# A change to a kernel

A Trainium2 kernel in Tile for eight cores. Each change is traced through the code before it is run; then its result is given, and at the end why.

## The inputs

From the reference program:

~~~python
kernel_name = 'mk_xattn_ffn_d1_seqx_r4_3042fd'
~~~

The reference program's inputs, by name, type and shape, before any split over the cores:

~~~text
x: bfloat16 [4, 512, 512]
ctx_2048: bfloat16 [4, 512, 512]
L0_ffn_Wr: bfloat16 [512, 8]
L0_ffn_Wg: bfloat16 [8, 512, 512]
L0_ffn_Wu: bfloat16 [8, 512, 512]
L0_ffn_Wd: bfloat16 [8, 512, 512]
~~~

## The kernel

This version passes the check below.

~~~python
from concourse import mybir, bass
from concourse.libnrt import (
    TRN2_NUM_CORES_PER_NODE,
    PhysicalAddress,
    get_dma_mask_from_physical,
    logical_to_physical_core_id,
)
from concourse.masks import make_identity
F = mybir.dt.float32
B = mybir.dt.bfloat16
U32 = mybir.dt.uint32
I32 = mybir.dt.int32
A = mybir.AluOpType
AF = mybir.ActivationFunctionType
X = mybir.AxisListType.X
C1 = 52
KC = 24576.0
def core_rank(phys, node):
    return [logical_to_physical_core_id(c, node, trn_type="TRN2") for c in range(TRN2_NUM_CORES_PER_NODE)].index(phys)
def route(phys, node, rank):
    me = core_rank(phys, node)
    dst = logical_to_physical_core_id(me - me % 8 + rank, node, trn_type="TRN2")
    return PhysicalAddress.from_phys(dst), get_dma_mask_from_physical(phys, dst)
def arms_needed():
    n = TRN2_NUM_CORES_PER_NODE
    maps = [[logical_to_physical_core_id(c, node, trn_type="TRN2") for c in range(n)] for node in range(4)]
    if all(m == maps[0] for m in maps):
        return n
    return 2 * n if maps[0] == maps[2] and maps[1] == maps[3] else 4 * n
def input_shard_spec():
    return {
        "x": (("core_a", "core_b"), "hbm", None),
        "ctx_2048": (("core_a", "core_b"), "hbm", None),
    }
def kernel(tc, ins, outs):
    nc = tc.nc
    out = outs[0]
    groups = [list(range(8))]
    with tc.sbuf_pool(name="sb", bufs=1) as sb, tc.psum_pool(name="ps", bufs=2) as pp:
        every = sb.tile([128, 2, 8, 2, 256], B, name="every")
        cx = [sb.tile([128, 2, n], B, name="cx%d" % n) for n in (512, 528)]
        ident = sb.tile([128, 128], B, name="ident")
        make_identity(nc, ident[:])
        nc.vector.memset(every[:, 0, 1:8].rearrange("p b c d -> p (b c d)").bitcast(F), 0.0)
        nc.gpsimd.memset(every[:, 1, 1:8].rearrange("p b c d -> p (b c d)").bitcast(F), 0.0)
        with tc.collective(replica_groups=groups, shared_outs=[every[:], cx[0][:], cx[1][:]], sems=10) as cc:
            with tc.manual_schedule():
                program(tc, ins, out, sb, pp, cc, every, cx, ident)
def program(tc, ins, out, sb, pp, cc, every, cx, ident):
        nc = tc.nc
        V, S, G, T = nc.vector, nc.scalar, nc.gpsimd, nc.tensor
        POOL = mybir.EngineType.Pool
        def psum(tag, shape, dt=F):
            return pp.tile(shape, dt, name="p" + tag, tag=tag)
        def warm(n, tag="mm"):
            p = psum(tag, [128, 512])
            for i in range(n):
                T.matmul(p[:], zf[:, 0:128], zf[:], start=True, stop=True)
        xb = sb.tile([128, 2, 512], B, name="xb")
        cb = sb.tile([128, 2, 512], B, name="cb")
        wr = sb.tile([128, 4, 9], B, name="wr")
        wg = sb.tile([128, 8, 4, 512], B, name="wg")
        wu = sb.tile([128, 8, 4, 512], B, name="wu")
        wd = sb.tile([128, 8, 4, 512], B, name="wd")
        for n in range(2):
            nc.sync.dma_start(out=cb[:, n], in_=ins["ctx_2048"][0, n * 128:n * 128 + 128])
        nc.sync.dma_start(out=xb[:], in_=ins["x"][0].rearrange("(a p) d -> p a d", p=128))
        nc.sync.dma_start(out=wr[:, :, 0:8], in_=ins["L0_ffn_Wr"][:].rearrange("(k p) e -> p k e", p=128))
        def load_gu(e):
            a = nc.sync.dma_start(out=wg[:, e], in_=ins["L0_ffn_Wg"][e].rearrange("(k p) f -> p k f", p=128))
            nc.sync.dma_start(out=wu[:, e], in_=ins["L0_ffn_Wu"][e].rearrange("(k p) f -> p k f", p=128))
            return a
        load_gu(0)
        load_gu(1)
        S.preload_act_table(AF.Sqrt)
        eps = sb.tile([128, 1], F, name="eps")
        V.memset(eps[:], 1e-5)
        zf = sb.tile([128, 512], B, name="zf")
        V.memset(zf[:], 0.0)
        sc9 = sb.tile([128, 2, 9], F, name="sc9")
        V.memset(sc9[:], 1.0)
        ones = sb.tile([128, 128], B, name="ones")
        G.memset(ones[:], 1.0)
        G.memset(wr[:, :, 8:9], -1.0 / 512)
        um = sb.tile([128, 128], B, name="um")
        G.affine_select(um[:], ones[:], [[1, 128]], A.is_gt, 0.0, base=0, channel_multiplier=-1)
        G.affine_select(um[:], um[:], [[1, 128]], A.not_equal, -128.0, base=0, channel_multiplier=-1)
        iop = sb.tile([128, 64], F, name="iop")
        G.iota(iop[:], [[1, 64]], base=-128, channel_multiplier=0, allow_small_or_imprecise_dtypes=True)
        G.memset(iop[:, C1:64], 4096.0)
        io8 = sb.tile([128, 8], U32, name="io8")
        G.iota(io8[:], [[1, 8]], base=0, channel_multiplier=0)
        sid = sb.tile([128, 1], F, name="sid")
        for h in range(2):
            G.iota(sid[64 * h:64 * h + 64], [[0, 1]], base=-128, channel_multiplier=1, allow_small_or_imprecise_dtypes=True)
            G.affine_select(sid[64 * h:64 * h + 64], sid[64 * h:64 * h + 64], [[0, 1]], A.is_ge, 4096.0,
                            base=C1 - 1, channel_multiplier=-1)
        hT = sb.tile([128, 8, 4, 2, 64], B, name="hT")
        warm(3)
        cam = sb.tile([128, 8], B, name="cam")
        st = sb.tile([128, 2, 6], F, name="st")
        mv = sb.tile([128, 2, 2], F, name="mv")
        nm1 = sb.tile([128, 2], F, name="nm1")
        sd1 = sb.tile([128, 2], F, name="sd1")
        rs1 = sb.tile([128, 2], F, name="rs1")
        xc = sb.tile([128, 2, 512], F, name="xc")
        cmx = sb.tile([8, 1], F, name="cmx")
        cdg = sb.tile([8, 8], B, name="cdg")
        csafe = sb.tile([128, 8], F, name="csafe")
        cs1 = sb.tile([128, 8], F, name="cs1")
        own = sb.tile([128, 1040], B, name="own")
        cdq0 = own[:, 1024:1040].bitcast(F)
        csum = sb.tile([128, 8], F, name="csum")
        xT = sb.tile([128, 4, 2, 128], B, name="xT")
        cmT = psum("g", [8, 128], B)
        cbp = psum("g", [128, 8])
        csp = psum("u", [128, 8])
        pxT = psum("u", [128, 4, 2, 128], B)
        for n in range(2):
            V.tensor_reduce(cam[:, 4 * n:4 * n + 4], cb[:, n].rearrange("p (k c) -> p k c", k=4), X, A.max,
                            apply_absolute_value=True)
        T.transpose(cmT[:], cam[:], ident[:])
        for k in range(4):
            for i in range(2):
                T.transpose(pxT[:, k, i], xb[:, i, k * 128:k * 128 + 128], ident[:])
        S.copy(xT[:], pxT[:])
        V.bn_stats(st[:, 0], xb[:, 0])
        V.tensor_reduce(cmx[:], cmT[:], X, A.max)
        V.bn_aggr(mv[:, 0], st[:, 0])
        V.tensor_scalar(cdg[:], ident[0:8, 0:8], cmx[:], None, A.mult)
        T.matmul(cbp[:], ones[0:8, :], cdg[:], start=True, stop=True)
        V.tensor_scalar(nm1[:, 0:1], mv[:, 0, 0:1], -1.0, None, A.mult)
        G.tensor_scalar(xc[:, 0], xb[:, 0], nm1[:, 0:1], 1.0, A.add, A.mult)
        V.bn_stats(st[:, 1], xb[:, 1])
        V.tensor_scalar(csafe[:], cbp[:], 1e-6, None, A.max)
        V.bn_aggr(mv[:, 1], st[:, 1])
        V.reciprocal(cs1[:], csafe[:])
        V.tensor_scalar(nm1[:, 1:2], mv[:, 1, 0:1], -1.0, None, A.mult)
        G.tensor_scalar(xc[:, 1], xb[:, 1], nm1[:, 1:2], 1.0, A.add, A.mult)
        V.tensor_scalar(cs1[:], cs1[:], 448.0, None, A.mult)
        V.tensor_scalar(cdq0, csafe[:], 1.0 / 448.0, None, A.mult)
        S.activation(sd1[:], mv[:, :, 1], AF.Sqrt, bias=eps[:], scale=1.0)
        V.reciprocal(rs1[:], sd1[:])
        for k in range(4):
            T.matmul(csp[:], ones[:], wr[:, k, 0:8], start=(k == 0), stop=(k == 3))
        warm(12)
        cq = sb.tile([128, 2, 2, 2, 128], F, name="cq")
        ct = sb.tile([128, 2, 512], B, name="ct")
        cd = sb.tile([128, 2, 512], B, name="cd")
        xq = sb.tile([128, 2, 4, 128], F, name="xq")
        xt = sb.tile([128, 2, 512], B, name="xt")
        xd = sb.tile([128, 2, 512], B, name="xd")
        xr = sb.tile([128, 2, 4, 128], B, name="xr")
        xv = sb.tile([128, 2, 4, 128], B, name="xv")
        xam = sb.tile([128, 2, 4], F, name="xam")
        xsafe = sb.tile([128, 2, 4], F, name="xsafe")
        xs1 = sb.tile([128, 2, 4], F, name="xs1")
        co = [own[:, 512 * h:512 * h + 512] for h in range(2)]
        cqf = [cq[:, h].rearrange("p a b c -> p (a b c)") for h in range(2)]
        xqf = [xq[:, h].rearrange("p b c -> p (b c)") for h in range(2)]
        xrf = [xr[:, h].rearrange("p b c -> p (b c)") for h in range(2)]
        rsb = rs1[:].unsqueeze(2).broadcast_to([128, 2, 4])
        def scale_act(o, i, s):
            S.activation(o, i, AF.Copy, scale=s)
        def scale_pool(o, i, s):
            G.tensor_scalar(o, i, s, 1.0, A.mult, A.mult)
        def times17(t, q):
            G.tensor_scalar(t, q, 17.0, 1.0, A.mult, A.mult)
        def absmax(i):
            V.tensor_reduce(xam[:, i], xc[:, i].rearrange("p (k c) -> p k c", k=4), X, A.max, apply_absolute_value=True)
        def rest(d, q, t):
            V.tensor_tensor(d, q, t, A.subtract)
        def join(r, t, d):
            V.tensor_tensor(r, t, d, A.add)
        def floor_ulp(r):
            return V.tensor_scalar(r, r, KC, KC, A.add, A.subtract)
        def cquant(h):
            for n in range(2):
                for kk in range(2):
                    k = 2 * h + kk
                    scale_act(cq[:, h, n, kk], cb[:, n, k * 128:k * 128 + 128], cs1[:, n * 4 + k:n * 4 + k + 1])
        cquant(1)
        times17(ct[:, 1], cqf[1])
        cquant(0)
        times17(ct[:, 0], cqf[0])
        absmax(0)
        absmax(1)
        V.tensor_tensor(xsafe[:], xam[:], rsb, A.mult)
        V.tensor_copy(csum[:], csp[:])
        V.tensor_scalar(xsafe[:], xsafe[:], 1e-4, None, A.max)
        V.reciprocal(xs1[:], xsafe[:])
        V.scalar_tensor_tensor(xs1[:], xs1[:], 448.0, rsb, A.mult, A.mult)
        rest(cd[:, 1], cqf[1], ct[:, 1])
        join(co[1], ct[:, 1], cd[:, 1])
        V.tensor_scalar(sc9[:, :, 0:8].rearrange("p a (k h) -> p a k h", h=2),
                        xsafe[:].unsqueeze(3).broadcast_to([128, 2, 4, 2]), 1.0 / 448.0, None, A.mult)
        floor_ulp(co[1])
        rest(cd[:, 0], cqf[0], ct[:, 0])
        join(co[0], ct[:, 0], cd[:, 0])
        last_round = floor_ulp(co[0])
        for i in range(2):
            for k in range(4):
                scale_act(xq[:, i, k], xc[:, i, k * 128:k * 128 + 128], xs1[:, i, k:k + 1])
            if i == 0:
                S.activation(xt[:, 0], xqf[0], AF.Copy, scale=17.0)
        parts = ((1, slice(512, 1040)), (0, slice(0, 512)))
        for arm in tc.SwitchCoreId([POOL], n=arms_needed()):
            phys = int(arm) % TRN2_NUM_CORES_PER_NODE
            rank = arm.logical % 8
            for n, part in parts:
                for to in (rank ^ 1, rank):
                    pa, mask = route(phys, arm.node_id_4, to)
                    cc.remote_dma(cx[n][:, rank % 2], own[:, part], remote_sem=cc.sems[8 + n], pid=pa.pnc,
                                  routing_id=pa.rid, dma_engine_mask=mask)
        for n, part in parts:
            cc.wait_inc(cc.sems[8 + n], 32, acquire=[cx[n][:]])
        gate = load_gu(2)
        tc.add_manual_dep(gate.ins, last_round.ins.name,
                          mybir.DependencyInfo(mybir.DependencyClass.Sync, mybir.DependencyReason.DATA),
                          reason="the swap goes first")
        for e in range(3, 8):
            load_gu(e)
        for j in range(2):
            for e in range(8):
                nc.sync.dma_start(
                    out=wd[:, e, :, j * 256:(j + 1) * 256],
                    in_=ins["L0_ffn_Wd"][e, :, j * 256:(j + 1) * 256].rearrange("(k p) f -> p k f", p=128))
        cdqk = sb.tile([128, 4, 4], F, name="cdqk")
        mw = sb.tile([128, 4, 4, 9], F, name="mw")
        ms = sb.tile([128, 4, 9], F, name="ms")
        mhl = sb.tile([128, 4, 2, 9], B, name="mhl")
        wqT = sb.tile([128, 4, 4, 128], B, name="wqT")
        xrT = sb.tile([128, 4, 2, 128], B, name="xrT")
        xvT = sb.tile([128, 4, 2, 128], B, name="xvT")
        mp = psum("g", [128, 4, 4, 9])
        KS = (2, 3, 0, 1)
        def cblk(k, n):
            at = (n % 2) * 256 + (k % 2) * 128
            return cx[k // 2][:, n // 2, at:at + 128]
        cps = {}
        def cturn(k, tag):
            cps[k] = psum(tag, [128, 4, 128], B)
            for n in range(4):
                T.transpose(cps[k][:, n], cblk(k, n), ident[:])
        def cevac(k, eng, ns=range(4)):
            if eng is V:
                V.tensor_tensor(wqT[:, k], cps[k][:], cdqk[:, k].unsqueeze(2).broadcast_to([128, 4, 128]), A.mult)
            else:
                for n in ns:
                    scale_act(wqT[:, k, n], cps[k][:, n], cdqk[:, k, n:n + 1])
        def turn(dst, src, i, tag, eng):
            p = psum(tag, [128, 4, 128], B)
            for k in range(4):
                T.transpose(p[:, k], src[:, i, k], ident[:])
            if eng is V:
                V.tensor_copy(dst[:, :, i], p[:])
            else:
                S.copy(dst[:, :, i], p[:])
        def project(k):
            for n in range(4):
                T.matmul(mp[:, k, n], cblk(k, n), wr[:, n], start=True, stop=True)
        aps = [psum("mm", [128, 512]) for i in range(2)]
        def attn(i, ks):
            for k in ks:
                T.matmul(aps[i][:], xvT[:, k, i], wqT[:, k].rearrange("p a b -> p (a b)"), start=False,
                         stop=(k == KS[3]))
        warm(3, "u")
        project(2)
        project(3)
        cturn(2, "tp")
        cturn(3, "tp")
        warm(1, "u")
        project(0)
        project(1)
        times17(xt[:, 1], xqf[1])
        rest(xd[:, 0], xqf[0], xt[:, 0])
        for a in range(2):
            V.tensor_copy(cdqk[:, :, 2 * a:2 * a + 2],
                          cx[1][:, a, 512:528].bitcast(F).rearrange("p (n k) -> p k n", k=4))
        join(xrf[0], xt[:, 0], xd[:, 0])
        rest(xd[:, 1], xqf[1], xt[:, 1])
        floor_ulp(xrf[0])
        join(xrf[1], xt[:, 1], xd[:, 1])
        V.tensor_tensor(mw[:], mp[:], cdqk[:].unsqueeze(3).broadcast_to([128, 4, 4, 9]), A.mult)
        floor_ulp(xrf[1])
        V.tensor_reduce(ms[:], mw[:].rearrange("p k n e -> p k e n"), X, A.add)
        for i in range(2):
            for k in range(4):
                scale_pool(xv[:, i, k], xr[:, i, k], sc9[:, i, 2 * k:2 * k + 1])
        cevac(2, S)
        cevac(3, S)
        for i in range(2):
            T.matmul(aps[i][:], ident[:], xb[:, i], start=True, stop=False)
        rp = psum("g", [128, 2, 9, 9])
        for i in range(2):
            for k in range(4):
                T.matmul(rp[:, i, 8], xT[:, k, i], wr[:, k], start=(k == 0), stop=(k == 3))
        turn(xrT, xr, 0, "u", S)
        V.tensor_copy(mhl[:, :, 0], ms[:])
        cturn(0, "tp")
        V.tensor_tensor(mhl[:, :, 1], ms[:], mhl[:, :, 0], A.subtract)
        turn(xrT, xr, 1, "u", V)
        cturn(1, "tp")
        cevac(0, S, (0, 1))
        turn(xvT, xv, 0, "u", S)
        cevac(0, S, (2, 3))
        for i in range(2):
            for k in range(4):
                T.matmul(rp[:, i, 2 * k:2 * k + 2], xrT[:, k, i], mhl[:, k], start=True, stop=True)
        cevac(1, V)
        attn(0, KS[:1])
        turn(xvT, xv, 1, "u", S)
        attn(0, KS[1:])
        attn(1, KS[:2])
        zs = sb.tile([128, 2, 9, 9], F, name="zs")
        V.tensor_tensor(zs[:], rp[:], sc9[:].unsqueeze(3).broadcast_to([128, 2, 9, 9]), A.mult)
        raw = sb.tile([128, 2, 9], F, name="raw")
        V.tensor_reduce(raw[:], zs[:].rearrange("p a g e -> p a e g"), X, A.add)
        z = sb.tile([128, 2, 8], F, name="z")
        top = sb.tile([128, 2, 8], F, name="top")
        idx = sb.tile([128, 2, 8], U32, name="idx")
        for i in range(2):
            V.scalar_tensor_tensor(z[:, i], csum[:], raw[:, i, 8:9], raw[:, i, 0:8], A.mult, A.add)
        for i in range(2):
            V.max(top[:, i], z[:, i])
        for i in range(2):
            V.max_index(idx[:, i], top[:, i], z[:, i])
        m12 = sb.tile([128, 2, 2, 8], F, name="m12")
        V.tensor_tensor(m12[:], io8[:].unsqueeze(1).unsqueeze(1).broadcast_to([128, 2, 2, 8]),
                        idx[:, :, 0:2].rearrange("p i j -> p j i").unsqueeze(3).broadcast_to([128, 2, 2, 8]), A.is_equal)
        mk = sb.tile([128, 2, 8], B, name="mk")
        V.tensor_tensor(mk[:], m12[:, 0], m12[:, 1], A.add)
        wsl = sb.tile([128, 8], F, name="wsl")
        G.memset(wsl[:], 0.0)
        G.memset(hT[:, :, :, :, C1:64], 0.0)
        most = sb.tile([128, 1], I32, name="most")
        pos = psum("g", [128, 2, 8])
        load = psum("u", [128, 2, 8])
        T.matmul(pos[:], um[:], mk[:], start=True, stop=True)
        T.matmul(load[:], ones[:], mk[:], start=True, stop=True)
        attn(1, KS[2:])
        warm(9, "tp")
        x2 = sb.tile([128, 2, 512], F, name="x2")
        x2n = sb.tile([128, 2, 512], B, name="x2n")
        st2 = sb.tile([128, 2, 6], F, name="st2")
        mv2 = sb.tile([128, 2, 2], F, name="mv2")
        sd2 = sb.tile([128, 2], F, name="sd2")
        rs2 = sb.tile([128, 2], F, name="rs2")
        nm2 = sb.tile([128, 2], F, name="nm2")
        poss = sb.tile([128, 2, 8], F, name="poss")
        def place(pr, at):
            V.tensor_tensor(pm[:, :, 2 * pr:2 * pr + 2], iop[:, 0:C1].unsqueeze(1).unsqueeze(1).broadcast_to([128, 2, 2, C1]),
                            at[:, :, 2 * pr:2 * pr + 2].unsqueeze(3).broadcast_to([128, 2, 2, C1]), A.is_equal)
        pm = sb.tile([128, 2, 8, C1], B, name="pm")
        pt = sb.tile([128, 2, 4, 128], B, name="pt")
        V.bn_stats(st2[:, 0], aps[0][:])
        V.bn_aggr(mv2[:, 0], st2[:, 0])
        place(0, pos)
        V.bn_stats(st2[:, 1], aps[1][:])
        S.copy(x2[:, 0], aps[0][:])
        V.bn_aggr(mv2[:, 1], st2[:, 1])
        S.activation(sd2[:], mv2[:, :, 1], AF.Sqrt, bias=eps[:], scale=1.0)
        S.copy(x2[:, 1], aps[1][:])
        S.preload_act_table(AF.Silu)
        V.tensor_reduce(most[:], load[:].rearrange("p a e -> p (a e)"), X, A.max)
        V.reciprocal(rs2[:], sd2[:])
        V.scalar_tensor_tensor(nm2[:], mv2[:, :, 0], -1.0, rs2[:], A.mult, A.mult)
        def norm(eng, i, c):
            eng.tensor_scalar(x2n[:, i, c], x2[:, i, c], rs2[:, i:i + 1], nm2[:, i:i + 1], A.mult, A.add)
        norm(G, 0, slice(0, 384))
        norm(V, 0, slice(384, 512))
        norm(V, 1, slice(0, 512))
        V.tensor_copy(poss[:], pos[:])
        mrs = []
        for i in range(2):
            mr = sb.tile([128, 4, 2, 64], B, name="mr%d" % i)
            mk3 = mk[:, i].rearrange("p (a b) -> p a b", b=2)
            for h in range(2):
                G.tensor_copy(mr[:, :, h], mk3[:, :, h if i == 0 else 1 - h].unsqueeze(2).broadcast_to([128, 4, 64]))
            mrs.append(mr)
        xg = sb.tile([128, 4, 4, 4, C1], B, name="xg")
        def gather(pr):
            for h in range(2):
                gp = [psum(("tp", "mm")[i], [128, 2, 2, C1]) for i in range(2)]
                for i in range(2):
                    for k in (2 * h, 2 * h + 1):
                        T.matmul(gp[i][:, k % 2], x2n[:, i, k * 128:k * 128 + 128], pm[:, i, 2 * pr:2 * pr + 2],
                                 start=True, stop=True)
                S.copy(xg[:, 2 * h:2 * h + 2, pr, 0:4:3], gp[0][:])
                V.tensor_copy(xg[:, 2 * h:2 * h + 2, pr, 1:3], gp[1][:])
        gap = sb.tile([128, 2], F, name="gap")
        th = sb.tile([128, 2], F, name="th")
        w12 = sb.tile([128, 2, 2], F, name="w12")
        wm = sb.tile([128, 2, 2, 8], F, name="wm")
        wts = sb.tile([128, 2, 8], B, name="wts")
        def route_weights():
            V.tensor_tensor(gap[:], top[:, :, 0], top[:, :, 1], A.subtract)
            V.scalar_tensor_tensor(gap[:], gap[:], 0.5, rs2[:], A.mult, A.mult)
            S.activation(th[:], gap[:], AF.Tanh)
            V.tensor_scalar(w12[:, 0], th[:], 0.5, 0.5, A.mult, A.add)
            V.tensor_scalar(w12[:, 1], th[:], -0.5, 0.5, A.mult, A.add)
            V.tensor_tensor(wm[:], m12[:], w12[:].unsqueeze(3).broadcast_to([128, 2, 2, 8]), A.mult)
            V.tensor_tensor(wts[:], wm[:, 0], wm[:, 1], A.add)
        def slot_weights():
            wsp = psum("mm", [128, 8])
            for e in range(8):
                for h in range(2):
                    i = h if e % 2 == 0 else 1 - h
                    T.matmul(wsp[64 * h:64 * h + C1, e:e + 1], pm[:, i, e], wts[:, i, e:e + 1], start=True, stop=True)
            for h in range(2):
                V.tensor_copy(wsl[64 * h:64 * h + C1], wsp[64 * h:64 * h + C1])
        def return_map(i):
            ptp = psum("mm", [128, 4, 128])
            for q in range(4):
                T.matmul(ptp[:, q], mrs[i][:, q].rearrange("p a b -> p (a b)"), um[:], start=True, stop=True)
            V.tensor_scalar(pt[:, i], ptp[:], sid[:], None, A.is_equal)
        yp = sb.tile([128, 2, 4, 2, 256], B, name="yp")
        def gate_up(e):
            pr, par = e // 2, e % 2
            pg = psum("g", [128, 4, 2 * C1])
            pu = psum("u", [128, 4, 2 * C1])
            for w, p in ((wg, pg), (wu, pu)):
                for f in range(4):
                    for k in range(4):
                        T.matmul(p[:, f], w[:, e, k, f * 128:f * 128 + 128],
                                 xg[:, k, pr, 2 * par:2 * par + 2].rearrange("p a b -> p (a b)"),
                                 start=(k == 0), stop=(k == 3))
            sg = sb.tile([128, 4, 2 * C1], B, name="sg", bufs=2)
            S.activation(sg[:], pg[:], AF.Silu)
            V.tensor_tensor(hT[:, e, :, :, 0:C1], pu[:].rearrange("p f (a b) -> p f a b", a=2),
                            sg[:].rearrange("p f (a b) -> p f a b", a=2), A.mult)
        def down(j, e):
            pr, par = e // 2, e % 2
            if j and e == 7:
                for c, eng in ((0, V), (1, S)):
                    py = psum(("g", "u")[c], [128, 128])
                    for f in range(4):
                        T.matmul(py[:], hT[:, e, f].rearrange("p a b -> p (a b)"),
                                 wd[:, e, f, 256 + c * 128:256 + c * 128 + 128], start=(f == 0), stop=(f == 3))
                    for p, at in ((slice(0, 64), par), (slice(64, 128), 1 - par)):
                        o = yp[p, j, pr, at, c * 128:c * 128 + 128]
                        if c:
                            S.activation(o, py[p], AF.Copy, scale=wsl[p, e:e + 1])
                        else:
                            V.tensor_scalar(o, py[p], wsl[p, e:e + 1], None, A.mult)
                return
            py = psum(("g", "u", "tp")[e % 3], [128, 256])
            for f in range(4):
                T.matmul(py[:], hT[:, e, f].rearrange("p a b -> p (a b)"), wd[:, e, f, j * 256:j * 256 + 256],
                         start=(f == 0), stop=(f == 3))
            for p, at in ((slice(0, 64), par), (slice(64, 128), 1 - par)):
                if e % 2:
                    V.tensor_scalar(yp[p, j, pr, at], py[p], wsl[p, e:e + 1], None, A.mult)
                else:
                    S.activation(yp[p, j, pr, at], py[p], AF.Copy, scale=wsl[p, e:e + 1])
        def combine(j):
            po = [psum("mm", [128, 256]) for i in range(2)]
            for qs in ((0, 1, 2), (3,)):
                for i in range(2):
                    for q in qs:
                        T.matmul(po[i][:], pt[:, i, q], yp[:, j, q, i], start=(q == 0), stop=(q == 3))
            for i in range(2):
                V.tensor_tensor(every[:, j, 0, i], po[i][:], x2[:, i, j * 256:j * 256 + 256], A.add)
        REST = 128 - C1
        def spill():
            iox = sb.tile([128, REST], F, name="iox")
            G.iota(iox[:], [[1, REST]], base=C1 - 128, channel_multiplier=0, allow_small_or_imprecise_dtypes=True)
            sp = sb.tile([128, 16], F, name="spos")
            px = sb.tile([128, REST], B, name="px")
            pxt = sb.tile([128, 128], B, name="pxt")
            xe = sb.tile([128, 4, REST], B, name="xe")
            he = sb.tile([128, 4, REST], B, name="he")
            se = sb.tile([128, 4, REST], B, name="se")
            ye = sb.tile([128, 512], B, name="ye")
            we = sb.tile([128, 1], F, name="we")
            def one(i, e):
                V.tensor_scalar(px[:], iox[:], sp[:, bass.ds(i * 8 + e, 1)], None, A.is_equal)
                tg = psum("tp", [128, 4, REST])
                for k in range(4):
                    T.matmul(tg[:, k], x2n[:, bass.ds(i, 1), k * 128:k * 128 + 128].rearrange("p a c -> p (a c)"),
                             px[:], start=True, stop=True)
                V.tensor_copy(xe[:], tg[:])
                tp = psum("mm", [128, 128], B)
                T.transpose(tp[0:REST], px[:], ident[:])
                V.tensor_copy(pxt[0:REST], tp[0:REST])
                tw = psum("mm", [128, 1])
                T.matmul(tw[0:REST], px[:], wts[:, bass.ds(i, 1), bass.ds(e, 1)].rearrange("p a e -> p (a e)"),
                         start=True, stop=True)
                V.tensor_copy(we[0:REST], tw[0:REST])
                pg = psum("g", [128, 4, REST])
                pu = psum("u", [128, 4, REST])
                for w, p in ((wg, pg), (wu, pu)):
                    for f in range(4):
                        for k in range(4):
                            T.matmul(p[:, f], w[:, bass.ds(e, 1), k, f * 128:f * 128 + 128].rearrange(
                                "p a c -> p (a c)"), xe[:, k], start=(k == 0), stop=(k == 3))
                S.activation(se[:], pg[:], AF.Silu)
                V.tensor_tensor(he[:], pu[:], se[:], A.mult)
                ty = psum("tp", [128, 512])
                for f in range(4):
                    T.matmul(ty[0:REST], he[:, f], wd[:, bass.ds(e, 1), f].rearrange("p a c -> p (a c)"),
                             start=(f == 0), stop=(f == 3))
                S.activation(ye[0:REST], ty[0:REST], AF.Copy, scale=we[0:REST])
                to = psum("mm", [128, 512])
                T.matmul(to[:], pxt[0:REST], ye[0:REST], start=True, stop=True)
                mine = x2[:, bass.ds(i, 1)].rearrange("p a c -> p (a c)")
                V.tensor_tensor(mine, to[:], mine, A.add)
            at = psum("g", [128, 16])
            T.matmul(at[:], um[:], mk[:].rearrange("p a e -> p (a e)"), start=True, stop=True)
            V.tensor_copy(sp[:], at[:])
            cnt = sb.tile([128, 16], I32, name="cnt")
            V.tensor_copy(cnt[:], load[:].rearrange("p a e -> p (a e)"))
            route_weights()
            with tc.For_i(0, 2, 1) as i:
                with tc.For_i(0, 8, 1) as e:
                    count = nc.values_load(cnt[0:1, bass.ds(i * 8 + e, 1)], min_val=0, max_val=128)
                    with tc.If(count > C1):
                        one(i, e)
        gather(0)
        deepest = nc.values_load(most[0:1, 0:1], min_val=0, max_val=128)
        with tc.If(deepest > C1):
            spill()
        for pr in range(1, 4):
            place(pr, poss)
        for e in range(8):
            gate_up(e)
            if e in (0, 2, 4):
                gather(e // 2 + 1)
            elif e == 1:
                route_weights()
            elif e == 5:
                slot_weights()
            elif e > 5:
                return_map(e - 6)
        of = out[:].flatten_outer_dims().rearrange("(r a p) d -> p r a d", r=8, p=128)
        pieces = [(slice(64 * h, 64 * h + 64), a) for a in range(2) for h in range(2)]
        def collect(j):
            for arm in tc.SwitchCoreId([POOL], n=arms_needed()):
                phys = int(arm) % TRN2_NUM_CORES_PER_NODE
                rank = arm.logical % 8
                if rank:
                    pa, mask = route(phys, arm.node_id_4, 0)
                    for n, (h, a) in enumerate(pieces):
                        cc.remote_dma(every[h, j, rank, a], every[h, j, 0, a], remote_sem=cc.sems[4 * j + n], pid=pa.pnc,
                                      routing_id=pa.rid, dma_engine_mask=mask)
                else:
                    cc.wait_entry_barrier(synchronizes=[every[:, j]])
                    n = 0
                    for r in range(1, 8):
                        src = logical_to_physical_core_id(arm.logical + r, arm.node_id_4, trn_type="TRN2")
                        n += bin(get_dma_mask_from_physical(src, phys)).count("1")
                    for m, (h, a) in enumerate(pieces):
                        cc.wait_inc(cc.sems[4 * j + m], n, acquire=[every[h, j, 1:8, a]])
            cols = slice(j * 256, j * 256 + 256)
            nc.sync.dma_start(out=of[:, 0, :, cols], in_=every[:, j, 0])
            for h, a in pieces:
                nc.sync.dma_start(out=of[h, 1:8, a, cols], in_=every[h, j, 1:8, a])
        for e in range(8):
            down(0, e)
        down(1, 0)
        combine(0)
        collect(0)
        for e in range(1, 8):
            down(1, e)
        combine(1)
        collect(1)
~~~

## The check

Each version is built for the chip and then run in the instruction-level simulator with its race detector on. The run must end, and the outputs must be finite and agree with the reference within bounds. A version can fail by a data race, a semaphore race, a deadlock, NaN or inf, wrong values, a read of memory that it has not written, or a refusal by the build. The simulator fills memory that was never written with NaN and refuses most reads of bytes that still belong to an earlier tile. Tile gives a tile its slot at its first write; tiles of one tag take their slots in the order in which the code first writes them, while other ready work may be reordered; a deadlock over slots is found when the kernel is built.

## Change 1, to the kernel above

~~~diff
--- before.py
+++ after.py
@@ -43,7 +43,7 @@
         make_identity(nc, ident[:])
         nc.vector.memset(every[:, 0, 1:8].rearrange("p b c d -> p (b c d)").bitcast(F), 0.0)
         nc.gpsimd.memset(every[:, 1, 1:8].rearrange("p b c d -> p (b c d)").bitcast(F), 0.0)
-        with tc.collective(replica_groups=groups, shared_outs=[every[:], cx[0][:], cx[1][:]], sems=10) as cc:
+        with tc.collective(replica_groups=groups, shared_outs=[every[:], cx[0][:], cx[1][:]], sems=11) as cc:
             with tc.manual_schedule():
                 program(tc, ins, out, sb, pp, cc, every, cx, ident)
 def program(tc, ins, out, sb, pp, cc, every, cx, ident):
@@ -183,6 +183,7 @@
         times17(ct[:, 1], cqf[1])
         cquant(0)
         times17(ct[:, 0], cqf[0])
+        G.tensor_tensor(cd[:, 0], cqf[0], ct[:, 0], A.subtract)
         absmax(0)
         absmax(1)
         V.tensor_tensor(xsafe[:], xam[:], rsb, A.mult)
@@ -190,19 +191,19 @@
         V.tensor_scalar(xsafe[:], xsafe[:], 1e-4, None, A.max)
         V.reciprocal(xs1[:], xsafe[:])
         V.scalar_tensor_tensor(xs1[:], xs1[:], 448.0, rsb, A.mult, A.mult)
+        for i in range(2):
+            for k in range(4):
+                scale_act(xq[:, i, k], xc[:, i, k * 128:k * 128 + 128], xs1[:, i, k:k + 1])
+            if i == 1:
+                S.activation(xt[:, 1], xqf[1], AF.Copy, scale=17.0)
         rest(cd[:, 1], cqf[1], ct[:, 1])
         join(co[1], ct[:, 1], cd[:, 1])
         V.tensor_scalar(sc9[:, :, 0:8].rearrange("p a (k h) -> p a k h", h=2),
                         xsafe[:].unsqueeze(3).broadcast_to([128, 2, 4, 2]), 1.0 / 448.0, None, A.mult)
         floor_ulp(co[1])
-        rest(cd[:, 0], cqf[0], ct[:, 0])
+        V.tensor_scalar(xt[:, 0], xqf[0], 17.0, None, A.mult)
         join(co[0], ct[:, 0], cd[:, 0])
         last_round = floor_ulp(co[0])
-        for i in range(2):
-            for k in range(4):
-                scale_act(xq[:, i, k], xc[:, i, k * 128:k * 128 + 128], xs1[:, i, k:k + 1])
-            if i == 0:
-                S.activation(xt[:, 0], xqf[0], AF.Copy, scale=17.0)
         parts = ((1, slice(512, 1040)), (0, slice(0, 512)))
         for arm in tc.SwitchCoreId([POOL], n=arms_needed()):
             phys = int(arm) % TRN2_NUM_CORES_PER_NODE
@@ -210,10 +211,10 @@
             for n, part in parts:
                 for to in (rank ^ 1, rank):
                     pa, mask = route(phys, arm.node_id_4, to)
-                    cc.remote_dma(cx[n][:, rank % 2], own[:, part], remote_sem=cc.sems[8 + n], pid=pa.pnc,
+                    cc.remote_dma(cx[n][:, rank % 2], own[:, part], remote_sem=cc.sems[9 + n], pid=pa.pnc,
                                   routing_id=pa.rid, dma_engine_mask=mask)
         for n, part in parts:
-            cc.wait_inc(cc.sems[8 + n], 32, acquire=[cx[n][:]])
+            cc.wait_inc(cc.sems[9 + n], 32, acquire=[cx[n][:]])
         gate = load_gu(2)
         tc.add_manual_dep(gate.ins, last_round.ins.name,
                           mybir.DependencyInfo(mybir.DependencyClass.Sync, mybir.DependencyReason.DATA),
@@ -272,11 +273,10 @@
         warm(1, "u")
         project(0)
         project(1)
-        times17(xt[:, 1], xqf[1])
-        rest(xd[:, 0], xqf[0], xt[:, 0])
         for a in range(2):
             V.tensor_copy(cdqk[:, :, 2 * a:2 * a + 2],
                           cx[1][:, a, 512:528].bitcast(F).rearrange("p (n k) -> p k n", k=4))
+        rest(xd[:, 0], xqf[0], xt[:, 0])
         join(xrf[0], xt[:, 0], xd[:, 0])
         rest(xd[:, 1], xqf[1], xt[:, 1])
         floor_ulp(xrf[0])
@@ -285,7 +285,7 @@
         floor_ulp(xrf[1])
         V.tensor_reduce(ms[:], mw[:].rearrange("p k n e -> p k e n"), X, A.add)
         for i in range(2):
-            for k in range(4):
+            for k in range(4 - i):
                 scale_pool(xv[:, i, k], xr[:, i, k], sc9[:, i, 2 * k:2 * k + 1])
         cevac(2, S)
         cevac(3, S)
@@ -296,6 +296,7 @@
             for k in range(4):
                 T.matmul(rp[:, i, 8], xT[:, k, i], wr[:, k], start=(k == 0), stop=(k == 3))
         turn(xrT, xr, 0, "u", S)
+        scale_act(xv[:, 1, 3], xr[:, 1, 3], sc9[:, 1, 6:7])
         V.tensor_copy(mhl[:, :, 0], ms[:])
         cturn(0, "tp")
         V.tensor_tensor(mhl[:, :, 1], ms[:], mhl[:, :, 0], A.subtract)
@@ -533,14 +534,15 @@
             elif e > 5:
                 return_map(e - 6)
         of = out[:].flatten_outer_dims().rearrange("(r a p) d -> p r a d", r=8, p=128)
-        pieces = [(slice(64 * h, 64 * h + 64), a) for a in range(2) for h in range(2)]
+        pieces = [[(slice(64 * h, 64 * h + 64), a) for a in range(2) for h in range(2)] for j in range(2)]
+        pieces[1][3:] = [(slice(64, 96), 1), (slice(96, 128), 1)]
         def collect(j):
             for arm in tc.SwitchCoreId([POOL], n=arms_needed()):
                 phys = int(arm) % TRN2_NUM_CORES_PER_NODE
                 rank = arm.logical % 8
                 if rank:
                     pa, mask = route(phys, arm.node_id_4, 0)
-                    for n, (h, a) in enumerate(pieces):
+                    for n, (h, a) in enumerate(pieces[j]):
                         cc.remote_dma(every[h, j, rank, a], every[h, j, 0, a], remote_sem=cc.sems[4 * j + n], pid=pa.pnc,
                                       routing_id=pa.rid, dma_engine_mask=mask)
                 else:
@@ -549,11 +551,11 @@
                     for r in range(1, 8):
                         src = logical_to_physical_core_id(arm.logical + r, arm.node_id_4, trn_type="TRN2")
                         n += bin(get_dma_mask_from_physical(src, phys)).count("1")
-                    for m, (h, a) in enumerate(pieces):
+                    for m, (h, a) in enumerate(pieces[j]):
                         cc.wait_inc(cc.sems[4 * j + m], n, acquire=[every[h, j, 1:8, a]])
             cols = slice(j * 256, j * 256 + 256)
             nc.sync.dma_start(out=of[:, 0, :, cols], in_=every[:, j, 0])
-            for h, a in pieces:
+            for h, a in pieces[j]:
                 nc.sync.dma_start(out=of[h, 1:8, a, cols], in_=every[h, j, 1:8, a])
         for e in range(8):
             down(0, e)
~~~

### Trace

1. The diff, hunk by hunk.
 - `sems=10` becomes `sems=11`.
 - A Pool `G.tensor_tensor` now writes `cd[:, 0]` from `cqf[0]` and `ct[:, 0]`; the Vector `rest(cd[:, 0], ...)` goes.
 - The `xq` loop moves up behind `xs1`; inside it `xt[:, 1]` is now written by ScalarE. `xt[:, 0]` is now written by a Vector `tensor_scalar`, between `floor_ulp(co[1])` and `join(co[0], ...)`.
 - The swap's semaphores go from `8 + n` to `9 + n`, in both the sends and the waits.
 - Pool's `times17(xt[:, 1], ...)` is removed; `rest(xd[:, 0], ...)` moves behind the two `cdqk` copies.
 - The Pool `xv` loop runs `range(4 - i)`; a ScalarE `scale_act` writes `xv[:, 1, 3]` after `turn(xrT, xr, 0, "u", S)`.
 - `pieces` becomes one list per `j`; list 1 has its last 64-partition piece cut in two. Sends, waits and output DMAs use `pieces[j]`.

2. Semaphore indices. The swap uses `cc.sems[9 + n]` with n = 1, then 0: indices 10 and 9. The gather uses `cc.sems[4 * j + n]`. For j = 0 there are 4 pieces: 0, 1, 2, 3. For j = 1 there are 5 pieces: 4, 5, 6, 7, 8. Does the fifth piece meet a swap semaphore? Index 8 is no longer the swap's, and 10 is the highest of eleven. The sets 0–3, 4–8 and 9–10 are disjoint, so no wait can be met by another stream's increments.

3. The pieces themselves. The comprehension gives, in order, (0:64, 0), (64:128, 0), (0:64, 1), (64:128, 1) for each j. `pieces[1][3:] = [...]` replaces the one entry at index 3 with (64:96, 1) and (96:128, 1). The two inner lists are separate objects, so `pieces[0]` stays at four. Coverage for j = 1: partitions 0–127 with a = 0, 0–63 with a = 1, 64–95 with a = 1, 96–127 with a = 1. Nothing is missing or doubled.

4. Counts on the receiving core. Each of ranks 1 to 7 sends one DMA per piece with its mask, and rank 0 waits for `n`, the sum of the mask bit counts over r = 1..7. Does a 32-partition piece raise its semaphore by less than a 64-partition one? The wait's formula goes by mask bits, not by partitions. The Trainium skill's DMA page states that on the ordinary HWDGE path the engine count used divides the slowest dim of both sides, and that the full increment is made up in any case. For a mask of 16, 32 rows give 2 rows per engine; 8 bits would give 4. No count that divides 64 among powers of two up to 16 fails to divide 32. The first trip m = 0 waits on sems[4], the fourth m = 3 on sems[7] for `every[64:96, 1, 1:8, 1]`, the last m = 4 on sems[8] for `every[96:128, 1, 1:8, 1]`. The send side uses the same enumeration, so sender n and waiter m agree.

5. The output after the waits. `of[h, 1:8, a, cols]` is read from `every[h, j, 1:8, a]` for the same `h, a` as the acquire. Each output DMA of the loop over `pieces[j]` reads exactly one acquired region. On nonzero ranks the region holds the zeros of the two opening memsets. `wait_entry_barrier(synchronizes=[every[:, j]])` still covers the whole half. The five DMAs write disjoint rows and columns of `out`.

6. The Pool subtract. It reads `cqf[0]` (fp32, written by ScalarE in `cquant(0)`) and `ct[:, 0]` (bf16, written by the Pool instruction just before). Could a Pool core read stale bytes from its predecessor? Both instructions cover all 128 partitions and each core works on its own 16, and the tile dependency is tracked besides. All operands lie in SBUF, so the ban on Pool access to PSUM is not touched. The result is bf16 of q − t, the formula `rest` had. Its reader, `join(co[0], ct[:, 0], cd[:, 0])`, comes later in code on Vector. An elementwise subtract accumulates nothing.

7. The moved `xq` loop. It reads `xs1`, whose last write, `V.scalar_tensor_tensor(xs1[:], ...)`, stands directly above it, and `xc`, written by Pool long before. Trip i = 0: four scales into `xq[:, 0, 0..3]`. Trip i = 1: four more, then `xt[:, 1]` from `xqf[1]`, complete at that point. Vector's `xt[:, 0]` reads `xqf[0]`, finished in trip 0. Each of the two `xt` halves thus has exactly one writer, with value bf16(17·q) on either engine.

8. Does this make a cycle between ScalarE and Vector? ScalarE waits for `xs1`, which precedes the wait on Vector's queue. Vector then waits at `xt[:, 0]` for ScalarE's first four scales, which need nothing later from Vector. `join(co[0])` and `last_round` follow; Pool's swap follows those, and `gate` waits on `last_round`. Every edge points back in code order, so the chain ends.

9. The removed `times17(xt[:, 1])` and the moved `rest`. `rest(xd[:, 1], xqf[1], xt[:, 1])` now finds the ScalarE write from step 7, much earlier. `rest(xd[:, 0])` stands after the `cdqk` copies, which wait on `cx[1]`; could the swap need `xd`? The swap sends `own`, whose last writes are `floor_ulp(co[0])`, `floor_ulp(co[1])` and `cdq0`, all earlier. `join(xrf[0], xt[:, 0], xd[:, 0])` still follows `rest`.

10. The `xv` split. Pool writes i = 0: k = 0..3; i = 1: k = 0, 1, 2. The missing block (1, 3) is `scale_act(xv[:, 1, 3], xr[:, 1, 3], sc9[:, 1, 6:7])`; the loop's column at k = 3 is 2·3 = 6, so the scale is the same. Is it written before `turn(xvT, xv, 1, "u", S)` reads it? It stands many lines above, and the transposes wait on both writers. `xr[:, 1]` comes from `floor_ulp(xrf[1])` on Vector, above. While ScalarE waits for it, Vector needs only `mp` and `cdqk` to get there, and neither waits on ScalarE's evacuations.

11. PSUM tags. No `psum(...)` call is added or moved: "g", "u", "tp", "mm" are first written in the same order. The new ScalarE scale delays the release of the next "u" slots only by one instruction that itself needs no slot.

12. Forecast. No fault is found in any place. The riskiest new access is the fifth gather piece on `cc.sems[8]`, closed by the move of the swap to `cc.sems[9 + n]` together with `sems=11`; next is `xv[:, 1, 3]`, closed by the `scale_act` line with column 6. The version should end with the reference's values.

Verdict before the run: it passes the check (chance of passing: 88 in 100).

### Result

The version passed the check.

## Why change 1 passed

A near version read memory that it had not written, or went out of bounds:

~~~text
concourse.bass_interp.WorkerFailure: Worker process crashed during simulation: 1 (exit code 1), 2 (exit code 1), 3 (exit code 1), 4 (exit code 1), 5 (exit code 1), 6 (exit code 1), 7 (exit code 1), 8 (exit code 1)
Worker 1 raised RuntimeError: Attempt to read data for sbuf tensor xq_230 (id: 42) accessed memory that's uninitialized
(The other workers' errors are in this exception's `raised`, and on stderr.)
~~~

From that version to this one:

~~~diff
--- before.py
+++ after.py
@@ -192,4 +192,9 @@
         V.reciprocal(xs1[:], xsafe[:])
         V.scalar_tensor_tensor(xs1[:], xs1[:], 448.0, rsb, A.mult, A.mult)
+        for i in range(2):
+            for k in range(4):
+                scale_act(xq[:, i, k], xc[:, i, k * 128:k * 128 + 128], xs1[:, i, k:k + 1])
+            if i == 1:
+                S.activation(xt[:, 1], xqf[1], AF.Copy, scale=17.0)
         rest(cd[:, 1], cqf[1], ct[:, 1])
         join(co[1], ct[:, 1], cd[:, 1])
@@ -200,9 +205,4 @@
         join(co[0], ct[:, 0], cd[:, 0])
         last_round = floor_ulp(co[0])
-        for i in range(2):
-            for k in range(4):
-                scale_act(xq[:, i, k], xc[:, i, k * 128:k * 128 + 128], xs1[:, i, k:k + 1])
-            if i == 1:
-                S.activation(xt[:, 1], xqf[1], AF.Copy, scale=17.0)
         parts = ((1, slice(512, 1040)), (0, slice(0, 512)))
         for arm in tc.SwitchCoreId([POOL], n=arms_needed()):
~~~

The place that could most easily have broken is `xt[:, 0]`. The change gives it to Vector: `V.tensor_scalar(xt[:, 0], xqf[0], 17.0, None, A.mult)`, placed between `floor_ulp(co[1])` and `join(co[0], ct[:, 0], cd[:, 0])`. It reads all of `xq[:, 0]`, so the four ScalarE scales that write it must stand earlier in the code. The moved loop does that: it now comes directly after the last write of `xs1`, ahead of `rest(cd[:, 1], cqf[1], ct[:, 1])`, and trip i = 0 writes `xq[:, 0, 0]` to `xq[:, 0, 3]`.

In the near version the same loop stood after `last_round = floor_ulp(co[0])`, behind the Vector read. Dependencies are taken from the accesses in code order, so a read written before its producer gets no wait for it. Its message names the tensor: "Attempt to read data for sbuf tensor xq_230 (id: 42) accessed memory that's uninitialized". It does not name the instruction, but the two versions differ only in where that loop stands, and the Vector read of `xqf[0]` is the only instruction of the near version that reads `xq` ahead of the loop.

The other risk, five pieces for j = 1, is closed by `sems=11` and `9 + n`: gather on 0 to 8, swap on 9 and 10.

On a chip. No chip run of this version is shown, and a pass in the simulator leaves that open.

The trace in hindsight. The forecast was right. Step 7 decided it: it placed the four scales into `xq[:, 0]` before Vector's read of `xqf[0]`. Step 12 nevertheless ranked the fifth gather piece as riskiest and left this read out.

Step 7 is false in "value bf16(17·q) on either engine" only if the engines round differently, which nothing printed shows; the pass settles that the values stay within bounds. The index sets of step 2, the coverage of step 3 and the column 6 of step 10 recount correctly. Step 10 is too narrow in "Vector needs only `mp` and `cdqk` to get there": `rest(xd[:, 1], xqf[1], xt[:, 1])` also needs ScalarE's `xq` and `xt[:, 1]`, but ScalarE writes these before the new `scale_act`, so no cycle arises.

Step 4 rested partly on a guess: masks and their bit counts come from `get_dma_mask_from_physical`, whose body is not printed. The result settles that every announced count was met in the simulator.

To carry over. When a change gives a tile's reader to another engine and moves it up, check that every write of the bytes it reads stands earlier in the code, because a tracked dependency only reaches back to writes already issued.
